# A change to a kernel

A Trainium2 kernel in raw Bass. Each change is traced through the code before it is run; then its result is given, and at the end why.

## The inputs

From the reference program:

~~~python
kernel_name = 'mk_adaln_d1_jaxref_r8_1b7f66'
_drawn_inputs = setup_inputs
def setup_inputs(seed: int=0):
    np.random.seed(seed)
    _w = jnp.asarray
    def _L0_attn_setup():
        import jax, jax.numpy as jnp
        import numpy as np
        B, T, C = (2, 256, 128)
        DIM, H = (128, 16)
        HD = DIM // H
        key = jax.random.key(seed)
        ks = jax.random.split(key, 6)
        s_in = 1.0 / np.sqrt(C)
        s_proj = 1.0 / np.sqrt(DIM)
        return {'x': jax.random.normal(ks[0], (B, T, C), dtype=jnp.float32), 'Wqkv': jax.random.normal(ks[1], (C, 3 * DIM), dtype=jnp.float32) * s_in, 'bqkv': jnp.zeros((3 * DIM,), dtype=jnp.float32), 'r_sigma': jnp.float32(0.1), 'Wproj': jax.random.normal(ks[2], (DIM, C), dtype=jnp.float32) * s_proj, 'bproj': jnp.zeros((C,), dtype=jnp.float32)}
    _L0_attn_in = _L0_attn_setup()
    def _L0_ffn_setup():
        import jax, jax.numpy as jnp
        import numpy as np
        B, T, D_IN, D_OUT = (4, 256, 128, 128)
        N_EXPERTS, N_ACTIVE = (8, 2)
        key = jax.random.key(seed)
        k1, k2, k3, k4, k5 = jax.random.split(key, 5)
        s_in = 1.0 / np.sqrt(D_IN)
        x = jax.random.normal(k1, (B, T, D_IN), dtype=jnp.float32)
        w_router = jax.random.uniform(k2, (N_EXPERTS, D_IN), jnp.float32, -s_in, s_in)
        b_router = jax.random.uniform(k3, (N_EXPERTS,), jnp.float32, -s_in, s_in)
        w_experts = jax.random.uniform(k4, (N_EXPERTS, D_OUT, D_IN), jnp.float32, -s_in, s_in)
        b_experts = jax.random.uniform(k5, (N_EXPERTS, D_OUT), jnp.float32, -s_in, s_in)
        return {'x': x, 'w_router': w_router, 'b_router': b_router, 'w_experts': w_experts, 'b_experts': b_experts}
    _L0_ffn_in = _L0_ffn_setup()
    _L0_c = _w((lambda *s: np.random.randn(*s).astype(np.float32) * 0.05)(16, 128))
    _L0_wmod = _w((lambda *s: np.random.randn(*s).astype(np.float32) * 0.05)(128, 6 * 128) * 128 ** (-0.5))
    _d = {'L0_attn_x': _L0_attn_in['x'], 'L0_attn_Wqkv': _L0_attn_in['Wqkv'], 'L0_attn_bqkv': _L0_attn_in['bqkv'], 'L0_attn_r_sigma': _L0_attn_in['r_sigma'], 'L0_attn_Wproj': _L0_attn_in['Wproj'], 'L0_attn_bproj': _L0_attn_in['bproj'], 'L0_ffn_w_router': _L0_ffn_in['w_router'], 'L0_ffn_b_router': _L0_ffn_in['b_router'], 'L0_ffn_w_experts': _L0_ffn_in['w_experts'], 'L0_ffn_b_experts': _L0_ffn_in['b_experts'], 'L0_c': _L0_c, 'L0_wmod': _L0_wmod}
    _x0 = _d['L0_attn_x']
    _d['L0_attn_x'] = jax.random.normal(jax.random.fold_in(jax.random.key(seed), 1), (16, 256, 128), dtype=_x0.dtype)
    del _x0
    return _d
def setup_inputs(seed=0):
    import zlib
    import numpy as np
    out = dict(_drawn_inputs(seed))
    spreads = {'L0_attn_bqkv': (0.0, 0.1), 'L0_attn_bproj': (0.0, 0.614)}
    factors = {'L0_ffn_b_experts': 8.0}
    for name, (base, spread) in spreads.items():
        noise = np.random.default_rng([zlib.crc32(name.encode()), seed]).standard_normal(out[name].shape)
        drawn = base * np.exp(spread * noise) if base else spread * noise
        out[name] = jnp.asarray(drawn.astype(out[name].dtype))
    for name, factor in factors.items():
        out[name] = (out[name] * factor).astype(out[name].dtype)
    return out
~~~

## The kernel

This version passes the check below. Parts that the changes do not touch are left out, as marked.

~~~python
from contextlib import ExitStack
import concourse.bass as bass
from concourse import mybir
F32 = mybir.dt.float32
F32R = mybir.dt.float32r
U32 = mybir.dt.uint32
ALU = mybir.AluOpType
ACT = mybir.ActivationFunctionType
AX = mybir.AxisListType
LN_EPS = 1e-5
GATE_MIN = 0.25
def adaln_block(nc, x, w_qkv, b_qkv, sigma, w_proj, b_proj, w_router, b_router, w_experts, b_experts, cond, w_mod, out):
    NB, T, C = x.shape
    P = 128
    NT = T // P
    NE = w_router.shape[0]
    HD = 8
    H = C // HD
    R = 4
    G = H // R
    ROWS = P // R
    VH = 40
    NC = 4
    EC = NE // NC
    STEPS = NE * NT
    NQKV = 3 * C
    NN = 2 * R * 2 * G
    xv = x.rearrange("b (p t) c -> b p (t c)", t=NT)
    ov = out.rearrange("b (p t) c -> b p (t c)", t=NT)
    rb_dram = nc.dram_tensor("rb_rows", [NB, 3 * C], F32).ap()
    with ExitStack() as ctx:
        def sb(name, shape, dt=F32):
            return ctx.enter_context(nc.sbuf_tensor(name, shape, dt))
        def sem(name):
            return ctx.enter_context(nc.semaphore(name))
        scores = ctx.enter_context(nc.psum_tensor("scores", [P, R, NT * T], F32))
        att_ps = ctx.enter_context(nc.psum_tensor("att_ps", [P, 512], F32))
        ffn_ps = ctx.enter_context(nc.psum_tensor("ffn_ps", [P, 512], F32))
        mid_ps = ctx.enter_context(nc.psum_tensor("mid_ps", [P, 512], F32))
        qkv_ps = ctx.enter_context(nc.psum_tensor("qkv_ps", [P, 512], F32))
        x_all = sb("x_all", [P, NB, NT * C])
        rb_all = sb("rb_all", [P, NB, 3 * C])
# ... lines 43 to 98 left out
        logit = sb("logit", [P, NT, NE])
        top = sb("top", [P, NT, NE])
        topi = sb("topi", [P, NT, NE], U32)
        eq = sb("eq", [P, NT, 2, NE])
        mask = sb("mask", [P, 2, NT, 2, NE], F32R)
        mask_t = sb("mask_t", [2 * NE, T], F32R)
        acc = sb("acc", [P, 2, NT, C])
        gated = sb("gated", [P, 2, NT * C])
        prod = sb("prod", [P, NE, NT, C])
        ld_c = sem("ld_c")
        ld_mod = sem("ld_mod")
        ld_gate = sem("ld_gate")
        ld_x = sem("ld_x")
# ... lines 112 to 152 left out
        be_ok = sem("be_ok")
# ... lines 154 to 164 left out
        h1_ok = sem("h1_ok")
# ... lines 166 to 195 left out
        r_ps = sem("r_ps")
        logit_ok = sem("logit_ok")
        top_ok = sem("top_ok")
        topi_ok = sem("topi_ok")
        eq_ok = sem("eq_ok")
        mask_ok = sem("mask_ok")
        m_ps = sem("m_ps")
        m_sb = sem("m_sb")
        b_ps = sem("b_ps")
        acc_init = sem("acc_init")
        f_ps = sem("f_ps")
        acc_step = sem("acc_step")
        gated_ok = sem("gated_ok")
        res_ok = sem("res_ok")
        prod_ok = sem("prod_ok")
        sum_ok = sem("sum_ok")
        last_ps = sem("last_ps")
        last_step = sem("last_step")
        last_ok = sem("last_ok")
        def has(b):
            return 0 <= b < NB
        def f_bank(b, c):
            if b <= NB - 4:
                return (qkv_ps, ffn_ps, att_ps if b < NB - 4 else qkv_ps, ffn_ps)[c][:, :]
            if b == NB - 3:
                return (qkv_ps, ffn_ps)[c % 2][:, :]
            if b == NB - 2:
                return (qkv_ps[:, :], scores[:, 0, :], scores[:, 1, :], scores[:, 3, :])[c]
            return (ffn_ps[:, :], att_ps[:, :], qkv_ps[:, :], scores[:, 1, :])[c]
        def x_bank(b):
            return qkv_ps[:, 0:T] if b < 2 else mid_ps[:, T:2 * T]
        def v_bank(b):
            return qkv_ps if b > 0 else ffn_ps
        def p_bank(b):
            return mid_ps if b < NB - 1 else scores[:, 2, :]
        def b_bank(b):
            return mid_ps[:, 0:NT * C] if b < NB - 1 else scores[:, 2, 0:NT * C]
        def norm_tile(b):
            return (slice(0, NN), slice(0, T)) if b == 0 else (slice(0, P), slice(0, P))
        def stacked(b):
            return 16 * (7 * (b // 2 + 1) - (2 if b % 2 == 0 else 0))
        def steps(b, n):
            return STEPS * b + n - (STEPS // 2 if b == NB - 1 else 0)
        hl_f = hl[:, :, :].bitcast(F32)
# ... lines 240 to 299 left out
        def _(pool):
            nc.gpsimd.memset(ident[:, :], 0.0).then_inc(ident_z, 1)
            pool.wait_ge(ident_z, 1)
            nc.gpsimd.affine_select(out=ident[:, :], in_=ident[:, :], compare_op=ALU.not_equal, fill=1.0, base=0,
                                    pattern=[[-1, P]], channel_multiplier=1).then_inc(ident_ok, 1)
            nc.gpsimd.memset(expo[:, :], -0.5).then_inc(expo_ok, 1)
            nc.gpsimd.memset(eps[:, :], LN_EPS * C).then_inc(expo_ok, 1)
            nc.gpsimd.iota(slot_e[:, :, :, :], [[0, NT], [0, 2], [1, NE]], base=0, channel_multiplier=0,
                           allow_small_or_imprecise_dtypes=True).then_inc(slot_ok, 1)
            pool.wait_ge(expo_ok, 2)
            pool.wait_ge(cols_ok, 1)
            def preset(par, half):
                nc.gpsimd.tensor_copy(st[:, par, :, half * T:(half + 1) * T],
                                      ones_col[:, half:half + 1].unsqueeze(1).broadcast_to([P, G, T])).then_inc(st_ok[par], 1)
            def rsqrt(n, b, par, bn, ve_ok, rstd_ok):
                pool.wait_ge(bn, b + 1)
                nc.gpsimd.tensor_tensor(ve[:, n, :], stats[:, n, par, 2:6:3], eps[:, :], ALU.add).then_inc(ve_ok, 1)
                pool.wait_ge(ve_ok, b + 1)
                nc.gpsimd.tensor_tensor(rstd[:, n, :], ve[:, n, :], expo[:, :], ALU.pow).then_inc(rstd_ok, 1)
            def normalise(b, par):
                pool.wait_ge(rstd1, b + 1)
                for t in range(NT):
                    i = nc.gpsimd.tensor_scalar(xn[:, par, t * C:(t + 1) * C], x_all[:, b, t * C:(t + 1) * C],
                                                stats[:, 0, par, 3 * t + 1:3 * t + 2], rstd[:, 0, t:t + 1], ALU.subtract, ALU.mult)
                i.then_inc(xn_ok, 1)
            def gate(b):
                par = b % 2
                pool.wait_ge(acc_step, STEPS * (b + 1))
                nc.gpsimd.tensor_tensor(gated[:, par, :].rearrange("p (t c) -> p t c", t=NT), acc[:, par, :, :],
                                        rb_all[:, b, 2 * C:3 * C].unsqueeze(1).broadcast_to([P, NT, C]), ALU.mult).then_inc(gated_ok, 1)
                pool.wait_ge(gated_ok, b + 1)
                nc.gpsimd.tensor_tensor(x_all[:, b, :], x_all[:, b, :], gated[:, par, :], ALU.add).then_inc(res_ok, 1)
            def weigh(k):
                par = k % 2
                pool.wait_ge(ld_rb[par], 16 * (k // 2 + 1))
                if k == 0:
                    pool.wait_ge(ld_proj, 16)
                else:
                    pool.wait_ge(proj_ps, k)
                nc.gpsimd.tensor_tensor(wg[:, :], wproj_sb[:, :], rb_all[:, k, 0:C], ALU.mult).then_inc(wg_ok, 1)
                xs = x_all[:, k, :].rearrange("p (t c) -> p t c", t=NT)
                nc.gpsimd.tensor_tensor(xs, xs, rb_all[:, k, C:2 * C].unsqueeze(1).broadcast_to([P, NT, C]), ALU.add).then_inc(xp_ok, 1)
            def step(k):
                par = k % 2
                if k < 0:
                    rsqrt(0, k + 2, par, bn1, ve1, rstd1)
                    if k == -1:
                        normalise(k + 2, par)
                        pool.wait_ge(norm_ok, 1)
                        preset(1, 0)
                        preset(1, 1)
# ... lines 351 to 365 left out
            def tail():
                b = NB - 1
                rsqrt(1, b, b % 2, bn2, ve2, rstd2)
                pool.wait_ge(x2n_ok, NB)
                gate(b - 2)
                pool.wait_ge(h2_hi_ok, NB)
                nc.gpsimd.tensor_tensor(h2_lo[:, b % 2, :], h2[:, :], h2_hi[:, b % 2, :].bitcast(F32), ALU.subtract).then_inc(h2_parts, 1)
                q = (b - 1) % 2
                wide = gated[:, q, :].rearrange("p (t c) -> p t c", t=NT)
                for e in range(1, NE // 2):
                    pool.wait_ge(prod_ok, e + 1)
                    if e > 1:
                        pool.wait_ge(sum_ok, e - 1)
                    nc.gpsimd.tensor_tensor(wide, wide if e > 1 else prod[:, 0, :, :], prod[:, e, :, :], ALU.add).then_inc(sum_ok, 1)
                pool.wait_ge(acc_step, steps(b, 0))
                pool.wait_ge(sum_ok, NE // 2 - 1)
                nc.gpsimd.tensor_tensor(wide, wide, acc[:, q, :, :], ALU.add).then_inc(sum_ok, 1)
                pool.wait_ge(sum_ok, NE // 2)
                nc.gpsimd.tensor_tensor(wide, wide, rb_all[:, b - 1, 2 * C:3 * C].unsqueeze(1).broadcast_to([P, NT, C]), ALU.mult).then_inc(gated_ok, 1)
                pool.wait_ge(gated_ok, b)
                nc.gpsimd.tensor_tensor(x_all[:, b - 1, :], x_all[:, b - 1, :], gated[:, q, :], ALU.add).then_inc(res_ok, 1)
            preset(0, 0)
            for k in range(-2, NB):
# ... lines 389 to 391 left out
        def _(act):
# ... lines 393 to 396 left out
            act.wait_ge(ct_ps, 1)
            nc.scalar.activation(silu_t[:, 0, :], ffn_ps[:, 0:NB], ACT.Exp, scale=-1.0).then_inc(c_exp, 1)
            def preset():
                act.wait_ge(cols_ok, 1)
                nc.scalar.copy(st[:, 0, :, T:2 * T], ones_col[:, 1:2].unsqueeze(1).broadcast_to([P, G, T])).then_inc(st_ok[0], 1)
            def weights():
                act.wait_ge(ld_qkv, 16)
                for a in range(2):
                    i = nc.scalar.copy(wqk_sb[:, a, :].rearrange("p (r d g) -> p r d g", r=R, d=HD),
                                       wqkv_sb[:, a * C:(a + 1) * C].rearrange("p (r g d) -> p r d g", r=R, g=G))
                i.then_inc(wqk_ok, 1)
            def high_parts():
                act.wait_ge(qkf_ok, 1)
                nc.scalar.copy(hl[:, 0:4:2, :], qkf[:, :, :]).then_inc(hi_ok, 1)
            def norm_high(b):
                act.wait_ge(n_ps, b + 1)
                nc.scalar.copy(norm_hi[norm_tile(b)], qkv_ps[norm_tile(b)]).then_inc(nh_ok, 1)
            def first_low_rows():
                act.wait_ge(lo_ok, 1)
                act.wait_ge(st_ok[0], 2)
                nc.scalar.dma_start(st_f[2:P:4, 0, :, :], hl_f[:, 1:3, :]).then_inc(st_in[0], 16)
            def first_norm_rows():
                act.wait_ge(norm_ok, 1)
                nc.scalar.dma_start(st_f[3:P:16, 0, :, 0:T], np_f[0:NN // 2, :]).then_inc(st_in[0], 16)
            def exp(k, g, half):
                n = G * k + g
                act.wait_ge((qk_a, qk_b)[half], n + 1)
                if k > 0:
                    act.wait_ge(pv_done, n - G + 1)
                nc.scalar.activation(probs[:, g, 2 * half:2 * half + 2, :], scores[:, 2 * half:2 * half + 2, :], ACT.Exp,
                                     scale=two_sigma).then_inc((exp_a, exp_b)[half], 1)
            def start_acc(b):
                act.wait_ge(b_ps, b + 1)
                if b >= 2:
                    act.wait_ge(gated_ok, b - 1)
                nc.scalar.copy(acc[:, b % 2, :, :].rearrange("p t c -> p (t c)"), b_bank(b)).then_inc(acc_init, 1)
            def heads_out(b):
                act.wait_ge(pv_done, G * (b + 1))
                nc.scalar.copy(o_sb[:, :], att_ps[:, 0:T]).then_inc(o_ok, 1)
            def second_norm(b):
                act.wait_ge(x2t_ps, b + 1)
                if b > 0:
                    act.wait_ge(h2_parts, b)
                nc.scalar.activation(h2[:, :], mid_ps[:, 0:T], ACT.Identity, bias=shift_col[:, 1, b:b + 1],
                                     scale=scale_col[:, 1, b:b + 1]).then_inc(h2_ok, 1)
            def mask_rows(b):
                act.wait_ge(m_ps, b + 1)
                nc.scalar.copy(mask_t[:, :], mid_ps[0:2 * NE, 0:T]).then_inc(m_sb, 1)
            def step(k):
                if has(k):
# ... lines 447 to 450 left out
                if k == -1:
# ... lines 452 to 458 left out
                    act.wait_ge(ld_be, 32)
                    nc.scalar.copy(be_hi[:, :], be_sb[:, :]).then_inc(be_hi_ok, 1)
                if has(k):
                    exp(k, 1, 0)
                    exp(k, 1, 1)
                if has(k + 1) and k >= 0:
                    norm_high(k + 1)
                if has(k):
                    exp(k, 2, 0)
                    exp(k, 2, 1)
                if has(k - 2):
                    start_acc(k - 2)
                if has(k):
                    exp(k, 3, 0)
                    exp(k, 3, 1)
                if has(k + 2):
                    act.wait_ge(xt_ps, k + 3)
                    if k == -2:
                        act.wait_ge(mod_sb, 2)
                    nc.scalar.activation(h1[:, :], x_bank(k + 2), ACT.Identity, bias=shift_col[:, 0, k + 2:k + 3],
                                         scale=scale_col[:, 0, k + 2:k + 3]).then_inc(h1_ok, 1)
                if has(k - 1):
                    second_norm(k - 1)
            def last():
                b = NB - 1
                exp(b, 0, 0)
                exp(b, 0, 1)
                heads_out(b - 1)
                exp(b, 1, 0)
                exp(b, 1, 1)
                mask_rows(b - 2)
                exp(b, 2, 0)
                start_acc(b - 2)
                exp(b, 2, 1)
                second_norm(b - 1)
                exp(b, 3, 0)
                exp(b, 3, 1)
# ... lines 496 to 523 left out
        def _(dve):
            v = nc.vector
            def columns():
                v.tensor_reduce(ones_col[:, 0:1], ident[:, 11:P:16], AX.X, ALU.add)
                v.tensor_reduce(ones_col[:, 1:2], ident[:, 3:P:16], AX.X, ALU.add).then_inc(cols_ok, 1)
# ... lines 529 to 547 left out
            def first_parts():
                dve.wait_ge(qkf_ok, 1)
                v.tensor_tensor(sq[:, :, :], qkf[:, :, :], qkf[:, :, :], ALU.mult).then_inc(sq_ok, 1)
                dve.wait_ge(hi_ok, 1)
                v.tensor_tensor(hl[:, 1:4:2, :], qkf[:, :, :], hl_f[:, 0:4:2, :], ALU.subtract).then_inc(lo_ok, 1)
# ... lines 553 to 569 left out
            def gate_rows():
# ... lines 571 to 578 left out
                dve.wait_ge(ld_bp, 16)
                v.tensor_tensor(rb16[:, 0:C], g_up[:, 0, :], g_down[:, 0, :], ALU.add).then_inc(g_step, 1)
                v.tensor_tensor(rb16[:, 2 * C:3 * C], g_up[:, 1, :], g_down[:, 1, :], ALU.add).then_inc(gates_ok, 1)
                dve.wait_ge(g_step, 5)
                v.tensor_tensor(rb16[:, C:2 * C], rb16[:, 0:C], bp16[:, :], ALU.mult).then_inc(gates_ok, 1)
            def expert_weights(half):
                if half == 0:
# ... lines 586 to 588 left out
                else:
                    v.tensor_copy(we_t[:, 512:2 * 512], mid_ps[:, :]).then_inc(wet_sb, 1)
                    dve.wait_ge(be_hi_ok, 1)
                    dve.wait_ge(nw_ok, 3)
                    v.scalar_tensor_tensor(be_parts[:, :], be_hi[:, :].bitcast(F32), be_col[0:2 * NE, :], be_sb[:, :], ALU.mult, ALU.add).then_inc(be_ok, 1)
            def ln_stats(n, b, par, done):
                v.bn_stats(stats[:, n, par, :], x_all[:, b, :].rearrange("p (t c) -> p c t", t=NT)).then_inc(done, 1)
            def experts(b, c):
                q = b % 2
                bank = f_bank(b, c)
                dve.wait_ge(f_ps, NC * b + c + 1)
                for e in range(EC):
                    for t in range(NT):
                        j = NT * (EC * (c if b != NB - 2 else c - NC // 2) + e) + t
                        y = bank[:, (t * EC + e) * C:(t * EC + e + 1) * C]
                        m = mask[:, q, t, 0, EC * c + e:EC * c + e + 1].bitcast(F32)
                        if j < NT and b == NB - 1:
                            dve.wait_ge(gated_ok, b - 1)
                            dve.wait_ge(mask_ok, b + 1)
                            v.tensor_scalar(acc[:, q, t, :], y, m, None, ALU.mult).then_inc(acc_step, 1)
                            continue
                        if j < NT:
                            dve.wait_ge(acc_init, b + 1)
                        else:
                            dve.wait_ge(acc_step, steps(b, j - NT + 1))
                        v.scalar_tensor_tensor(acc[:, q, t, :], y, m, acc[:, q, t, :], ALU.mult, ALU.add).then_inc(acc_step, 1)
            def queries_keys(b):
                dve.wait_ge(qk_ps, b + 1)
                if b == 0:
                    dve.wait_ge(bqk_ok, 1)
                v.tensor_tensor(qkf[:, :, :], qkv_ps[:, :].rearrange("p (a n) -> p a n", a=2),
                                bqk_col[:, :].unsqueeze(2).broadcast_to([P, 2, T]), ALU.add).then_inc(qkf_ok, 1)
            def high_parts(b):
                dve.wait_ge(st_in[(b - 1) % 2], stacked(b - 1))
                v.tensor_tensor(hl[:, 0:4:2, :], qkv_ps[:, :].rearrange("p (a n) -> p a n", a=2),
                                bqk_col[:, :].unsqueeze(2).broadcast_to([P, 2, T]), ALU.add).then_inc(hi_ok, 1)
            def norm_rows(b):
                dve.wait_ge(n_ps, b + 1)
                if b == 0:
                    v.tensor_copy(norm_hi[norm_tile(b)], qkv_ps[norm_tile(b)]).then_inc(nh_ok, 1)
                dve.wait_ge(nh_ok, b + 1)
                if b == 0:
                    dve.wait_ge(nw_ok, 3)
                tile = norm_tile(b)
                v.scalar_tensor_tensor(norm_parts[tile], norm_hi[tile].bitcast(F32), lo_col[tile[0], :], qkv_ps[tile],
                                       ALU.mult, ALU.add).then_inc(norm_ok, 1)
            def values(b):
                dve.wait_ge(v_ps, b + 1)
                if b == 1:
                    dve.wait_ge(vpad1_ok, 1)
                v.tensor_tensor(vpad[:, b % 2, :, :, 0:HD],
                                v_bank(b)[:, 0:NT * C].rearrange("p (t h d) -> p t h d", t=NT, d=HD),
                                bq_all[:, 2 * C:3 * C].rearrange("p (h d) -> p h d", d=HD).unsqueeze(1).broadcast_to([P, NT, H, HD]),
                                ALU.add).then_inc(v_ok, 1)
            def first_residual(b):
                dve.wait_ge(proj_ps, b + 1)
                dve.wait_ge(xp_ok, b + 1)
                v.tensor_tensor(x_all[:, b, :], p_bank(b)[:, 0:NT * C], x_all[:, b, :], ALU.add).then_inc(x1_ok, 1)
            def second_stats(b):
                dve.wait_ge(x1_ok, b + 1)
                ln_stats(1, b, b % 2, bn2)
            def normalise(b):
                par = b % 2
                dve.wait_ge(rstd2, b + 1)
                for t in range(NT):
                    i = v.tensor_scalar(x2n[:, par, t * C:(t + 1) * C], x_all[:, b, t * C:(t + 1) * C],
                                        stats[:, 1, par, 3 * t + 1:3 * t + 2], rstd[:, 1, t:t + 1], ALU.subtract, ALU.mult)
                i.then_inc(x2n_ok, 1)
            def mask_rows(b):
                dve.wait_ge(m_ps, b + 1)
                v.tensor_copy(mask_t[:, :], mid_ps[0:2 * NE, 0:T]).then_inc(m_sb, 1)
            def split_h2(b):
                par = b % 2
                dve.wait_ge(h2_ok, b + 1)
                v.tensor_copy(h2_hi[:, par, :], h2[:, :]).then_inc(h2_hi_ok, 1)
                dve.wait_ge(h2_hi_ok, b + 1)
                v.tensor_tensor(h2_lo[:, par, :], h2[:, :], h2_hi[:, par, :].bitcast(F32), ALU.subtract).then_inc(h2_parts, 1)
            def choose(b):
                dve.wait_ge(r_ps, b + 1)
                if b == 0:
                    dve.wait_ge(ld_br, 16)
                    dve.wait_ge(slot_ok, 1)
                v.tensor_tensor(logit[:, :, :], mid_ps[:, 0:NT * NE].rearrange("p (t e) -> p t e", t=NT),
                                br_all[:, :].unsqueeze(1).broadcast_to([P, NT, NE]), ALU.add).then_inc(logit_ok, 1)
                dve.wait_ge(logit_ok, b + 1)
                for t in range(NT):
                    i = v.max(top[:, t, :], logit[:, t, :])
                i.then_inc(top_ok, 1)
                dve.wait_ge(top_ok, b + 1)
                for t in range(NT):
                    i = v.max_index(topi[:, t, :], top[:, t, :], logit[:, t, :])
                i.then_inc(topi_ok, 1)
                dve.wait_ge(topi_ok, b + 1)
                v.tensor_tensor(eq[:, :, :, :], slot_e[:, :, :, :], topi[:, :, 0:2].unsqueeze(3).broadcast_to([P, NT, 2, NE]),
                                ALU.is_equal).then_inc(eq_ok, 1)
                dve.wait_ge(eq_ok, b + 1)
                v.tensor_tensor(mask[:, b % 2, :, :, :], eq[:, :, 0:1, :].broadcast_to([P, NT, 2, NE]),
                                eq[:, :, 1:2, :].broadcast_to([P, NT, 2, NE]), ALU.add).then_inc(mask_ok, 1)
            def split_weights():
                dve.wait_ge(wet_sb, 1)
                v.tensor_copy(we_hi[:, :], we_t[:, :]).then_inc(we_hi_ok, 1)
                dve.wait_ge(we_hi_ok, 1)
                v.tensor_tensor(we_lo[:, :], we_t[:, :], we_hi[:, :].bitcast(F32), ALU.subtract).then_inc(we_ok, 1)
            def first_stats(b):
                if b <= 2:
                    dve.wait_ge((ld_x, ld_x0, ld_x1)[b], 16)
                elif b >= 4:
                    dve.wait_ge(ld_xb[b % 2], 16 * (b // 2 - 1))
                ln_stats(0, b, b % 2, bn1)
            def step(k):
# ... lines 699 to 725 left out
                        queries_keys(k + 1)
                        high_parts(k + 1)
                if has(k - 2):
                    choose(k - 2)
                if has(k - 3):
                    experts(k - 3, 2)
                if has(k + 1):
                    norm_rows(k + 1)
                if has(k - 1):
                    first_residual(k - 1)
                if has(k - 1):
                    second_stats(k - 1)
                if has(k + 2):
                    first_stats(k + 2)
                if has(k - 2):
                    mask_rows(k - 2)
                if has(k - 1):
                    normalise(k - 1)
                if has(k - 2):
                    split_h2(k - 2)
                if has(k + 1):
                    values(k + 1)
                if has(k - 3):
                    experts(k - 3, 3)
                if k == 0:
                    split_weights()
                if has(k - 2):
                    experts(k - 2, 0)
            def last():
                b = NB - 1
                experts(b - 3, 1)
                choose(b - 2)
                experts(b - 3, 2)
                first_residual(b - 1)
                second_stats(b - 1)
                split_h2(b - 2)
                normalise(b - 1)
                experts(b - 3, 3)
                experts(b - 2, 0)
                choose(b - 1)
                split_h2(b - 1)
                experts(b - 2, 1)
                experts(b - 2, 2)
            def tail():
                b = NB - 1
# ... lines 771 to 776 left out
                experts(b - 1, 3)
                experts(b, 0)
                experts(b, 1)
                par = b % 2
                dve.wait_ge(last_ps, 1)
                dve.wait_ge(acc_step, steps(b, STEPS // 2))
                wide = acc[:, par, :, :].rearrange("p t c -> p (t c)")
                v.tensor_tensor(wide, wide, b_bank(b), ALU.add).then_inc(last_step, 1)
                dve.wait_ge(last_step, 1)
                v.tensor_tensor(acc[:, par, :, :], acc[:, par, :, :], rb_all[:, b, 2 * C:3 * C].unsqueeze(1).broadcast_to([P, NT, C]),
                                ALU.mult).then_inc(last_step, 1)
                dve.wait_ge(last_step, 2)
                v.tensor_tensor(x_all[:, b, :], x_all[:, b, :], wide, ALU.add).then_inc(last_ok, 1)
            dve.wait_ge(ident_ok, 1)
            columns()
            v.memset(vpad[:, 0, :, :, :].rearrange("p t h w -> p (t h w)"), 0.0).then_inc(vpad_ok, 1)
# ... lines 793 to 797 left out
        def _(pe):
            def warm_up(n, w=P, bank=None):
                for _ in range(n):
                    pe.matmul(scores[:, R - 1, 0:w] if bank is None else bank[:, 0:w], ident[:, :], ident[:, 0:w], start=True, stop=True)
            def modulation():
# ... lines 803 to 805 left out
                pe.wait_ge(ld_c, 16)
                pe.transpose(ffn_ps[:, 0:NB], c_sb[:, :], ident[0:NB, 0:NB]).then_inc(ct_ps, 1)
                warm_up(3)
                pe.wait_ge(c_silu, 1)
# ... lines 810 to 830 left out
            def qk_scores(k, g):
                n = G * k + g
                par = k % 2
                if g == 0:
                    pe.wait_ge(st_in[par], stacked(k))
                if n > 0:
                    pe.wait_ge(exp_a, n)
                else:
                    pe.wait_ge(g_step, 4)
                for t in range(NT):
                    for r in range(R):
                        rows = slice(r * ROWS, (r + 1) * ROWS)
                        if t == 0 and r == 2 and n > 0:
                            pe.wait_ge(exp_b, n)
                        i = pe.matmul(scores[:, r, t * T:(t + 1) * T], st[rows, par, g, t * P:(t + 1) * P],
                                      st[rows, par, g, T:2 * T], start=True, stop=True)
                        if t == NT - 1 and r % 2 == 1:
                            i.then_inc((qk_a, qk_b)[r // 2], 1)
            def pv(b, g, halves=range(NT)):
                if 0 in halves:
                    pe.wait_ge(exp_a, G * b + g + 1)
                    pe.wait_ge(exp_b, G * b + g + 1)
                    if g == 0:
                        pe.wait_ge(v_ok, b + 1)
                        if b > 0:
                            pe.wait_ge(o_ok, b)
                            if 3 <= b < NB - 1:
                                pe.wait_ge(acc_step, STEPS * (b - 3) + 3 * EC * NT)
                        else:
                            pe.wait_ge(wr_sb_ok, 1)
                for t in halves:
                    for r in range(R):
                        heads = vpad[:, b % 2, t, r * G:(r + 1) * G, :].rearrange("p h w -> p (h w)")
                        i = pe.matmul(att_ps[r * ROWS:(r + 1) * ROWS, 0:T], heads[:, g * ROWS:(g + 1) * ROWS],
                                      probs[:, g, r, t * T:(t + 1) * T], start=(g == 0 and t == 0), stop=(g == G - 1 and t == NT - 1))
                if NT - 1 in halves:
                    i.then_inc(pv_done, 1)
            def strips(n=R):
                return [slice(j * (P // n), (j + 1) * (P // n)) for j in range(n)]
# ... lines 870 to 881 left out
            def values(b):
                if b > 0:
                    pe.wait_ge(norm_ok, b + 1)
                for t in range(NT):
                    tokens = h1[:, t * P:(t + 1) * P]
                    for m in strips():
                        i = pe.matmul(v_bank(b)[m, t * C:(t + 1) * C], tokens[:, m], wqkv_sb[:, 2 * C:3 * C], start=True, stop=True)
                i.then_inc(v_ps, 1)
            def norms(b):
                pe.wait_ge(sq_ok, b + 1)
                if b == 0:
                    pe.wait_ge(nw_ok, 3)
                else:
                    pe.wait_ge(hi_ok, b + 1)
                rows, tokens = norm_tile(b)
                n = tokens.stop
                for j in range(rows.stop // ROWS):
                    a, t = j % 2, j // 2
                    i = pe.matmul(qkv_ps[j * ROWS:(j + 1) * ROWS, tokens], nw[:, :, :, :].rearrange("p r i g -> p (r i g)"),
                                  sq[:, a, t * n:(t + 1) * n], start=True, stop=True)
                i.then_inc(n_ps, 1)
            def turn_x(b):
                pe.wait_ge(xn_ok, b + 1)
                if b == 1:
                    pe.wait_ge(v_ok, b)
                    pe.wait_ge(norm_ok, b)
                elif b > 3:
                    pe.wait_ge(acc_init, b - 3)
                for t in range(NT):
                    i = pe.transpose(x_bank(b)[:, t * P:(t + 1) * P], xn[:, b % 2, t * C:(t + 1) * C], ident[:, :])
                i.then_inc(xt_ps, 1)
            def project(b):
                pe.wait_ge(o_ok, b + 1)
                pe.wait_ge(wg_ok, b + 1)
                if b == 0:
                    pe.wait_ge(wet_sb, 1)
                elif b < NB - 1:
                    pe.wait_ge(logit_ok, b)
                for t in range(NT):
                    tokens = o_sb[:, t * P:(t + 1) * P]
                    for m in strips():
                        i = pe.matmul(p_bank(b)[m, t * C:(t + 1) * C], tokens[:, m], wg[:, :], start=True, stop=True)
                i.then_inc(proj_ps, 1)
            def turn_x2(b):
                pe.wait_ge(x2n_ok, b + 1)
                if b > 0:
                    pe.wait_ge(acc_init, b)
                for t in range(NT):
                    i = pe.transpose(mid_ps[:, t * P:(t + 1) * P], x2n[:, b % 2, t * C:(t + 1) * C], ident[:, :])
                i.then_inc(x2t_ps, 1)
            def router(b):
                pe.wait_ge(h2_ok, b + 1)
                for t in range(NT):
                    tokens = h2[:, t * P:(t + 1) * P]
                    for m in strips(R if b < NB - 1 else 1):
                        i = pe.matmul(mid_ps[m, t * NE:(t + 1) * NE], tokens[:, m], wr_t[:, :], start=True, stop=True)
                i.then_inc(r_ps, 1)
            def turn_mask(b):
                if b == 0:
                    pe.wait_ge(ident_r_ok, 1)
                pe.wait_ge(mask_ok, b + 1)
                if b < NB - 2:
                    pe.wait_ge(x1_ok, b + 2)
                for t in range(NT):
                    i = pe.transpose(mid_ps[0:2 * NE, t * P:(t + 1) * P].bitcast(F32R),
                                     mask[:, b % 2, t, :, :].rearrange("p a e -> p (a e)"), ident_r[:, :])
                i.then_inc(m_ps, 1)
            def expert_bias(b):
                pe.wait_ge(m_sb, b + 1)
                if b == 0:
                    pe.wait_ge(be_ok, 1)
                for t in range(NT):
                    i = pe.matmul(b_bank(b)[:, t * C:(t + 1) * C], mask_t[:, t * P:(t + 1) * P], be_parts[:, :],
                                  start=b < NB - 1 or t == 0, stop=b < NB - 1)
                if b < NB - 1:
                    i.then_inc(b_ps, 1)
            def last_sum():
                for e in range(NE // 2):
# ... lines 960 to 963 left out
            def experts(b, c):
                if c == 0:
                    pe.wait_ge(h2_parts, b + 1)
                    if b == 0:
                        pe.wait_ge(we_ok, 1)
                if b <= NB - 4 and c == 0:
                    pe.wait_ge(v_ok, b + 4)
                elif b <= NB - 4 and c == 2 and b < NB - 4:
                    pe.wait_ge(o_ok, b + 3)
                elif b <= NB - 4 and c == 1:
                    if b > 0:
                        pe.wait_ge(acc_step, steps(b, 0))
                elif b <= NB - 3:
                    pe.wait_ge(acc_step, steps(b, (c - 1) * EC * NT))
                elif b == NB - 2 and c == 0:
                    pe.wait_ge(acc_step, steps(b - 1, 3 * EC * NT))
                elif b == NB - 1 and c == 3:
                    pe.wait_ge(acc_step, steps(b - 1, EC * NT))
                for t in range(NT):
                    dst = f_bank(b, c)[:, t * EC * C:(t + 1) * EC * C]
                    hi, lo = h2_hi[:, b % 2, t * P:(t + 1) * P], h2_lo[:, b % 2, t * P:(t + 1) * P]
                    es = slice(c * EC * C, (c + 1) * EC * C)
                    pe.matmul(dst, hi, we_hi[:, es], start=True, stop=False)
                    pe.matmul(dst, lo, we_hi[:, es], start=False, stop=False)
                    i = pe.matmul(dst, hi, we_lo[:, es], start=False, stop=True)
                i.then_inc(f_ps, 1)
            def last_experts(part):
                b = NB - 1
                if part == 0:
                    pe.wait_ge(h2_hi_ok, b + 1)
                    pe.wait_ge(acc_step, steps(b - 1, 0))
                    pe.wait_ge(prod_ok, EC)
                else:
                    pe.wait_ge(h2_parts, b + 1)
# ... lines 998 to 1018 left out
            def step(k):
# ... lines 1020 to 1029 left out
                if has(k - 1):
                    pv(k - 1, 2, (1,))
                if has(k - 1):
                    pv(k - 1, 3)
                if has(k - 2):
                    router(k - 2)
                if has(k + 1):
                    norms(k + 1)
                qk_scores(k, 1)
                if k == 0:
                    pe.wait_ge(wr_sb_ok, 1)
                    warm_up(3, P, att_ps)
                if has(k - 3):
                    experts(k - 3, 2)
                    experts(k - 3, 3)
                if k == 0:
                    warm_up(2, P, att_ps)
                qk_scores(k, 2)
                if has(k - 1):
                    project(k - 1)
                pv(k, 0)
                if has(k + 1):
                    values(k + 1)
                if has(k - 2):
                    turn_mask(k - 2)
                pv(k, 1)
                if has(k - 2):
                    expert_bias(k - 2)
                qk_scores(k, 3)
                pv(k, 2, (0,))
                if has(k - 2):
                    experts(k - 2, 0)
                if has(k - 1):
                    turn_x2(k - 1)
                if has(k + 2):
                    turn_x(k + 2)
                if has(k - 2):
                    experts(k - 2, 1)
            def last():
                b = NB - 1
                qk_scores(b, 0)
                pv(b - 1, 2, (1,))
                router(b - 2)
                pv(b - 1, 3)
                experts(b - 3, 2)
                qk_scores(b, 1)
                project(b - 1)
                experts(b - 3, 3)
                turn_mask(b - 2)
                qk_scores(b, 2)
                pv(b, 0)
                expert_bias(b - 2)
                experts(b - 2, 0)
                turn_x2(b - 1)
                pv(b, 1)
                qk_scores(b, 3)
                router(b - 1)
                pv(b, 2)
                experts(b - 2, 1)
                experts(b - 2, 2)
                turn_mask(b - 1)
# ... lines 1091 to 1113 left out
_INS = ['L0_attn_x', 'L0_attn_Wqkv', 'L0_attn_bqkv', 'L0_attn_r_sigma', 'L0_attn_Wproj', 'L0_attn_bproj',
        'L0_ffn_w_router', 'L0_ffn_b_router', 'L0_ffn_w_experts', 'L0_ffn_b_experts', 'L0_c', 'L0_wmod']
def kernel(**inputs):
# ... lines 1117 to 1122 left out
    for name in _INS:
# ... lines 1124 to 1127 left out
        args.append(nc.dram_tensor(f"in_{name}_dram", a.shape, _mybir.dt.from_np(a.dtype), kind="ExternalInput").ap())
    shape = inputs['L0_attn_x'].shape
    args.append(nc.dram_tensor("out_dram", shape, _mybir.dt.float32, kind="ExternalOutput").ap())
# ... lines 1131 to 1134 left out
~~~

## The check

Each version is built for the chip and then run in the instruction-level simulator with its race detector on. The run must end, and the outputs must be finite and agree with the reference within bounds. A version can fail by a data race, a semaphore race, a deadlock, NaN or inf, wrong values, a read of memory that it has not written, or a refusal by the build. The simulator fills memory that was never written with NaN and refuses most reads of bytes that still belong to an earlier tile.

## Change 1, to the kernel above

~~~diff
--- before.py
+++ after.py
@@ -23,6 +23,8 @@
     NC = 4
     EC = NE // NC
     STEPS = NE * NT
+    HE = NE // 2
+    WIDE = NB - 3
     NQKV = 3 * C
     NN = 2 * R * 2 * G
     xv = x.rearrange("b (p t) c -> b p (t c)", t=NT)
@@ -102,7 +104,7 @@
         eq = sb("eq", [P, NT, 2, NE])
         mask = sb("mask", [P, 2, NT, 2, NE], F32R)
         mask_t = sb("mask_t", [2 * NE, T], F32R)
-        acc = sb("acc", [P, 2, NT, C])
+        acc = sb("acc", [P, 2, 2, NT, C])
         gated = sb("gated", [P, 2, NT * C])
         prod = sb("prod", [P, NE, NT, C])
         ld_c = sem("ld_c")
@@ -203,6 +205,8 @@
         m_sb = sem("m_sb")
         b_ps = sem("b_ps")
         acc_init = sem("acc_init")
+        bias_in = sem("bias_in")
+        both_ok = sem("both_ok")
         f_ps = sem("f_ps")
         acc_step = sem("acc_step")
         gated_ok = sem("gated_ok")
@@ -229,7 +233,11 @@
         def p_bank(b):
             return mid_ps if b < NB - 1 else scores[:, 2, :]
         def b_bank(b):
+            if b < WIDE:
+                return mid_ps[:, T:T + NT * C]
             return mid_ps[:, 0:NT * C] if b < NB - 1 else scores[:, 2, 0:NT * C]
+        def m_bank(b):
+            return ffn_ps[0:2 * NE, 0:T] if b < WIDE else mid_ps[0:2 * NE, 0:T]
         def norm_tile(b):
             return (slice(0, NN), slice(0, T)) if b == 0 else (slice(0, P), slice(0, P))
         def stacked(b):
@@ -324,8 +332,13 @@
                 i.then_inc(xn_ok, 1)
             def gate(b):
                 par = b % 2
+                wide = gated[:, par, :].rearrange("p (t c) -> p t c", t=NT)
                 pool.wait_ge(acc_step, STEPS * (b + 1))
-                nc.gpsimd.tensor_tensor(gated[:, par, :].rearrange("p (t c) -> p t c", t=NT), acc[:, par, :, :],
+                if b < WIDE:
+                    pool.wait_ge(bias_in, b + 1)
+                    nc.gpsimd.tensor_tensor(wide, acc[:, par, 0, :, :], acc[:, par, 1, :, :], ALU.add).then_inc(both_ok, 1)
+                    pool.wait_ge(both_ok, b + 1)
+                nc.gpsimd.tensor_tensor(wide, wide if b < WIDE else acc[:, par, 0, :, :],
                                         rb_all[:, b, 2 * C:3 * C].unsqueeze(1).broadcast_to([P, NT, C]), ALU.mult).then_inc(gated_ok, 1)
                 pool.wait_ge(gated_ok, b + 1)
                 nc.gpsimd.tensor_tensor(x_all[:, b, :], x_all[:, b, :], gated[:, par, :], ALU.add).then_inc(res_ok, 1)
@@ -379,7 +392,7 @@
                     nc.gpsimd.tensor_tensor(wide, wide if e > 1 else prod[:, 0, :, :], prod[:, e, :, :], ALU.add).then_inc(sum_ok, 1)
                 pool.wait_ge(acc_step, steps(b, 0))
                 pool.wait_ge(sum_ok, NE // 2 - 1)
-                nc.gpsimd.tensor_tensor(wide, wide, acc[:, q, :, :], ALU.add).then_inc(sum_ok, 1)
+                nc.gpsimd.tensor_tensor(wide, wide, acc[:, q, 0, :, :], ALU.add).then_inc(sum_ok, 1)
                 pool.wait_ge(sum_ok, NE // 2)
                 nc.gpsimd.tensor_tensor(wide, wide, rb_all[:, b - 1, 2 * C:3 * C].unsqueeze(1).broadcast_to([P, NT, C]), ALU.mult).then_inc(gated_ok, 1)
                 pool.wait_ge(gated_ok, b)
@@ -429,7 +442,7 @@
                 act.wait_ge(b_ps, b + 1)
                 if b >= 2:
                     act.wait_ge(gated_ok, b - 1)
-                nc.scalar.copy(acc[:, b % 2, :, :].rearrange("p t c -> p (t c)"), b_bank(b)).then_inc(acc_init, 1)
+                nc.scalar.copy(acc[:, b % 2, 0, :, :].rearrange("p t c -> p (t c)"), b_bank(b)).then_inc(acc_init, 1)
             def heads_out(b):
                 act.wait_ge(pv_done, G * (b + 1))
                 nc.scalar.copy(o_sb[:, :], att_ps[:, 0:T]).then_inc(o_ok, 1)
@@ -466,8 +479,6 @@
                 if has(k):
                     exp(k, 2, 0)
                     exp(k, 2, 1)
-                if has(k - 2):
-                    start_acc(k - 2)
                 if has(k):
                     exp(k, 3, 0)
                     exp(k, 3, 1)
@@ -597,6 +608,21 @@
                 q = b % 2
                 bank = f_bank(b, c)
                 dve.wait_ge(f_ps, NC * b + c + 1)
+                if b < WIDE:
+                    h, t = c // NT, c % NT
+                    if c == 0 and b >= 2:
+                        dve.wait_ge(both_ok, b - 1)
+                    for e in range(HE):
+                        j = HE * c + e
+                        y = bank[:, e * C:(e + 1) * C]
+                        m = mask[:, q, t, 0, HE * h + e:HE * h + e + 1].bitcast(F32)
+                        a = acc[:, q, e % 2, t, :]
+                        if h == 0 and e < 2:
+                            v.tensor_scalar(a, y, m, None, ALU.mult).then_inc(acc_step, 1)
+                        else:
+                            dve.wait_ge(acc_step, STEPS * b + j - 1)
+                            v.scalar_tensor_tensor(a, y, m, a, ALU.mult, ALU.add).then_inc(acc_step, 1)
+                    return
                 for e in range(EC):
                     for t in range(NT):
                         j = NT * (EC * (c if b != NB - 2 else c - NC // 2) + e) + t
@@ -605,13 +631,13 @@
                         if j < NT and b == NB - 1:
                             dve.wait_ge(gated_ok, b - 1)
                             dve.wait_ge(mask_ok, b + 1)
-                            v.tensor_scalar(acc[:, q, t, :], y, m, None, ALU.mult).then_inc(acc_step, 1)
+                            v.tensor_scalar(acc[:, q, 0, t, :], y, m, None, ALU.mult).then_inc(acc_step, 1)
                             continue
                         if j < NT:
-                            dve.wait_ge(acc_init, b + 1)
+                            dve.wait_ge(acc_init, b - WIDE + 1)
                         else:
                             dve.wait_ge(acc_step, steps(b, j - NT + 1))
-                        v.scalar_tensor_tensor(acc[:, q, t, :], y, m, acc[:, q, t, :], ALU.mult, ALU.add).then_inc(acc_step, 1)
+                        v.scalar_tensor_tensor(acc[:, q, 0, t, :], y, m, acc[:, q, 0, t, :], ALU.mult, ALU.add).then_inc(acc_step, 1)
             def queries_keys(b):
                 dve.wait_ge(qk_ps, b + 1)
                 if b == 0:
@@ -656,7 +682,12 @@
                 i.then_inc(x2n_ok, 1)
             def mask_rows(b):
                 dve.wait_ge(m_ps, b + 1)
-                v.tensor_copy(mask_t[:, :], mid_ps[0:2 * NE, 0:T]).then_inc(m_sb, 1)
+                v.tensor_copy(mask_t[:, :], m_bank(b)).then_inc(m_sb, 1)
+            def add_bias(b):
+                dve.wait_ge(b_ps, b + 1)
+                dve.wait_ge(acc_step, STEPS * (b + 1))
+                wide = acc[:, b % 2, 1, :, :].rearrange("p t c -> p (t c)")
+                v.tensor_tensor(wide, wide, b_bank(b), ALU.add).then_inc(bias_in, 1)
             def split_h2(b):
                 par = b % 2
                 dve.wait_ge(h2_ok, b + 1)
@@ -729,16 +760,16 @@
                     choose(k - 2)
                 if has(k - 3):
                     experts(k - 3, 2)
+                if has(k - 1):
+                    first_residual(k - 1)
                 if has(k + 1):
                     norm_rows(k + 1)
-                if has(k - 1):
-                    first_residual(k - 1)
                 if has(k - 1):
                     second_stats(k - 1)
                 if has(k + 2):
                     first_stats(k + 2)
-                if has(k - 2):
-                    mask_rows(k - 2)
+                if has(k - 3):
+                    add_bias(k - 3)
                 if has(k - 1):
                     normalise(k - 1)
                 if has(k - 2):
@@ -750,6 +781,7 @@
                 if k == 0:
                     split_weights()
                 if has(k - 2):
+                    mask_rows(k - 2)
                     experts(k - 2, 0)
             def last():
                 b = NB - 1
@@ -761,6 +793,7 @@
                 split_h2(b - 2)
                 normalise(b - 1)
                 experts(b - 3, 3)
+                add_bias(b - 3)
                 experts(b - 2, 0)
                 choose(b - 1)
                 split_h2(b - 1)
@@ -780,10 +813,10 @@
                 par = b % 2
                 dve.wait_ge(last_ps, 1)
                 dve.wait_ge(acc_step, steps(b, STEPS // 2))
-                wide = acc[:, par, :, :].rearrange("p t c -> p (t c)")
+                wide = acc[:, par, 0, :, :].rearrange("p t c -> p (t c)")
                 v.tensor_tensor(wide, wide, b_bank(b), ALU.add).then_inc(last_step, 1)
                 dve.wait_ge(last_step, 1)
-                v.tensor_tensor(acc[:, par, :, :], acc[:, par, :, :], rb_all[:, b, 2 * C:3 * C].unsqueeze(1).broadcast_to([P, NT, C]),
+                v.tensor_tensor(acc[:, par, 0, :, :], acc[:, par, 0, :, :], rb_all[:, b, 2 * C:3 * C].unsqueeze(1).broadcast_to([P, NT, C]),
                                 ALU.mult).then_inc(last_step, 1)
                 dve.wait_ge(last_step, 2)
                 v.tensor_tensor(x_all[:, b, :], x_all[:, b, :], wide, ALU.add).then_inc(last_ok, 1)
@@ -906,7 +939,8 @@
                     pe.wait_ge(v_ok, b)
                     pe.wait_ge(norm_ok, b)
                 elif b > 3:
-                    pe.wait_ge(acc_init, b - 3)
+                    if b > 4:
+                        pe.wait_ge(bias_in, b - 4)
                 for t in range(NT):
                     i = pe.transpose(x_bank(b)[:, t * P:(t + 1) * P], xn[:, b % 2, t * C:(t + 1) * C], ident[:, :])
                 i.then_inc(xt_ps, 1)
@@ -924,8 +958,10 @@
                 i.then_inc(proj_ps, 1)
             def turn_x2(b):
                 pe.wait_ge(x2n_ok, b + 1)
-                if b > 0:
-                    pe.wait_ge(acc_init, b)
+                if 2 <= b < WIDE + 2:
+                    pe.wait_ge(bias_in, b - 1)
+                if b > WIDE:
+                    pe.wait_ge(acc_init, b - WIDE)
                 for t in range(NT):
                     i = pe.transpose(mid_ps[:, t * P:(t + 1) * P], x2n[:, b % 2, t * C:(t + 1) * C], ident[:, :])
                 i.then_inc(x2t_ps, 1)
@@ -940,14 +976,19 @@
                 if b == 0:
                     pe.wait_ge(ident_r_ok, 1)
                 pe.wait_ge(mask_ok, b + 1)
-                if b < NB - 2:
+                if b < WIDE:
+                    if b > 0:
+                        pe.wait_ge(acc_step, steps(b, 0))
+                elif b < NB - 2:
                     pe.wait_ge(x1_ok, b + 2)
                 for t in range(NT):
-                    i = pe.transpose(mid_ps[0:2 * NE, t * P:(t + 1) * P].bitcast(F32R),
+                    i = pe.transpose(m_bank(b)[:, t * P:(t + 1) * P].bitcast(F32R),
                                      mask[:, b % 2, t, :, :].rearrange("p a e -> p (a e)"), ident_r[:, :])
                 i.then_inc(m_ps, 1)
             def expert_bias(b):
                 pe.wait_ge(m_sb, b + 1)
+                if b < WIDE:
+                    pe.wait_ge(h1_ok, min(b + 5, NB))
                 if b == 0:
                     pe.wait_ge(be_ok, 1)
                 for t in range(NT):
@@ -971,18 +1012,17 @@
                 elif b <= NB - 4 and c == 2 and b < NB - 4:
                     pe.wait_ge(o_ok, b + 3)
                 elif b <= NB - 4 and c == 1:
-                    if b > 0:
-                        pe.wait_ge(acc_step, steps(b, 0))
+                    pe.wait_ge(m_sb, b + 1)
                 elif b <= NB - 3:
                     pe.wait_ge(acc_step, steps(b, (c - 1) * EC * NT))
                 elif b == NB - 2 and c == 0:
                     pe.wait_ge(acc_step, steps(b - 1, 3 * EC * NT))
                 elif b == NB - 1 and c == 3:
                     pe.wait_ge(acc_step, steps(b - 1, EC * NT))
-                for t in range(NT):
-                    dst = f_bank(b, c)[:, t * EC * C:(t + 1) * EC * C]
+                for t in (c % NT,) if b < WIDE else range(NT):
+                    dst = f_bank(b, c) if b < WIDE else f_bank(b, c)[:, t * EC * C:(t + 1) * EC * C]
                     hi, lo = h2_hi[:, b % 2, t * P:(t + 1) * P], h2_lo[:, b % 2, t * P:(t + 1) * P]
-                    es = slice(c * EC * C, (c + 1) * EC * C)
+                    es = slice(c // NT * HE * C, (c // NT + 1) * HE * C) if b < WIDE else slice(c * EC * C, (c + 1) * EC * C)
                     pe.matmul(dst, hi, we_hi[:, es], start=True, stop=False)
                     pe.matmul(dst, lo, we_hi[:, es], start=False, stop=False)
                     i = pe.matmul(dst, hi, we_lo[:, es], start=False, stop=True)
@@ -1033,8 +1073,6 @@
                     pv(k - 1, 3)
                 if has(k - 2):
                     router(k - 2)
-                if has(k + 1):
-                    norms(k + 1)
                 qk_scores(k, 1)
                 if k == 0:
                     pe.wait_ge(wr_sb_ok, 1)
@@ -1042,22 +1080,22 @@
                 if has(k - 3):
                     experts(k - 3, 2)
                     experts(k - 3, 3)
+                    expert_bias(k - 3)
+                if has(k - 1):
+                    project(k - 1)
+                if has(k + 1):
+                    norms(k + 1)
                 if k == 0:
                     warm_up(2, P, att_ps)
                 qk_scores(k, 2)
-                if has(k - 1):
-                    project(k - 1)
                 pv(k, 0)
                 if has(k + 1):
                     values(k + 1)
-                if has(k - 2):
-                    turn_mask(k - 2)
                 pv(k, 1)
-                if has(k - 2):
-                    expert_bias(k - 2)
                 qk_scores(k, 3)
                 pv(k, 2, (0,))
                 if has(k - 2):
+                    turn_mask(k - 2)
                     experts(k - 2, 0)
                 if has(k - 1):
                     turn_x2(k - 1)
@@ -1075,6 +1113,7 @@
                 qk_scores(b, 1)
                 project(b - 1)
                 experts(b - 3, 3)
+                expert_bias(b - 3)
                 turn_mask(b - 2)
                 qk_scores(b, 2)
                 pv(b, 0)
~~~

### Trace

1. Hunks, in order:
- Constants: `HE = 4`; `WIDE = NB - 3 = 13`.
- `acc` gains a dimension of 2.
- New semaphores: `bias_in`, `both_ok`.
- For b < 13, `b_bank` becomes `mid_ps` columns 256:512, and `m_bank` is `ffn_ps[0:16, 0:256]`.
- Pool `gate` adds the two accumulators; `tail` reads index 0.
- ACT: `start_acc` writes index 0 and leaves `step`.
- DVE `experts`: a wide branch, and `acc_init` counted from `b - WIDE + 1`.
- DVE `mask_rows` reads `m_bank`; `add_bias` is new.
- DVE `step`: `first_residual` goes before `norm_rows`; `add_bias(k - 3)` takes the place of `mask_rows(k - 2)`, which goes before `experts(k - 2, 0)`.
- DVE `last`: `add_bias(b - 3)` after `experts(b - 3, 3)`. DVE `tail` uses index 0.
- PE: changed waits in `turn_x`, `turn_x2`, `turn_mask`, `expert_bias` and `experts`; wide matmuls; `expert_bias`, `project`, `norms` and `turn_mask` reordered in `step`; `expert_bias(b - 3)` added in `last`.

2. Constants. NB=16, NT=2, T=256, NE=8, EC=2, STEPS=16. `b <= NB - 4` and `b < WIDE` both mean b ≤ 12. The growth of `acc` is 2*2*128*4 = 2048 bytes per partition, which is small.

3. Wide matmuls. Chunk c covers t = c % 2 and experts 4*(c//2) to +3. For c=3, `es` is 512:1024 and t=1. The output is 512 fp32 columns, one full bank. The DVE side has h=1, t=1 and mask index 4+e, so it agrees with the weights. The slice in `acc` is `[q, e % 2, t]`. All four (e%2, t) slots get an initial `tensor_scalar` at h=0, e<2, in chunks 0 and 1, so nothing unwritten is read.

4. Step counts. j = 4c+e. The wait is 16b+j-1, which means steps 0..j-2 are done. The slot used at e was last used at e-2, which is covered. For chunk 2, e=0 (j=8) waits for 7 steps, so j=0 is done; that slot (0, t=0) was last used at j=2, also covered. Each chunk gives 4 increments and a batch gives 16, as before.

5. `acc_init`. Only b = 13 and 14 can now call `start_acc`. The printed call is `start_acc(b - 2)` = 13 in `last`, giving 1 = 13-13+1. Batch 14 does its ACT part in lines left out. `turn_x2(14)` waits for `acc_init` 1, which agrees.

6. `m_bank` in `ffn_ps`. `turn_mask(b)` waits for `acc_step` 16b, so chunk 3 of the previous batch has been read. `experts(b, 1)` overwrites `ffn_ps` only after `m_sb` b+1. On DVE, `mask_rows(k - 2)` follows `experts(k - 3, 3)`, and PE issues `turn_mask(k - 2)` before `experts(k - 2, 0)`. No cycle appears here. The F32R transpose into 16 partitions keeps its former form.

7. Moved `norms(k + 1)`. It now follows `project(k - 1)`, which needs `logit_ok` k-1, `o_ok` k and `wg_ok` k. DVE issues `choose(k - 2)` before both `first_residual(k - 1)` and `norm_rows(k + 1)`. PE issues `project` before `norms`, so the DVE order matches. ACT's `norm_high(k + 1)` comes after `exp(k, 1, *)`, which needs only `qk_scores(k, 1)`. The place of `heads_out(k - 1)` in ACT `step` is left out and no conclusion is drawn from it.

8. Can `add_bias(k - 3)` in DVE `step` ever pass its waits? Its lines are `dve.wait_ge(b_ps, b + 1)` and `dve.wait_ge(acc_step, STEPS * (b + 1))`. The first trip is k=3, b=0, which needs `b_ps` 1 and `acc_step` 16.
- `b_ps` 1: PE reaches `expert_bias(0)` in step 3 after `experts(0, 3)`. Its waits are `m_sb` 1 (DVE step 2), `h1_ok` 5 (ACT step 2) and `be_ok`. They do not depend on this DVE wait.
- `acc_step` 16: every printed increment before the tail comes from DVE `experts`. `experts(0, 0)` at the end of step 2 gives 4, chunk 1 gives 8 and `experts(k - 3, 2)` = (0, 2) gives 12.
- The last four belong to `experts(0, 3)`.

9. Where is `experts(0, 3)` issued on DVE? After the change the step order is `choose`, `experts(k - 3, 2)`, `first_residual`, `norm_rows`, `second_stats`, `first_stats`, `add_bias(k - 3)`, `normalise(k - 1)`, `split_h2(k - 2)`, `values(k + 1)`, `experts(k - 3, 3)`. The hunk stops at `split_h2`, and the next starts around `if k == 0: split_weights()`. The lines `if has(k - 3): experts(k - 3, 3)` between them are untouched. `experts(0, 3)` is therefore behind the wait on the same queue. The Trainium skill's PSUM page calls VectorE's queue strict FIFO, so nothing behind the wait can be reached.

10. Could a left-out line supply the four? Lines 699 to 725 of DVE `step` are not printed. They stand before `choose`, and the printed `experts(k - 3, 3)` stays at its later place. The passing code's exact counts, such as `gate` waiting for STEPS*(b+1), leave room for only 16 increments per batch. At the wait the count is 12 and the target is 16. In `last` the call does follow `experts(b - 3, 3)`, where 16*13 is reachable, but the run never gets there.

11. Consequences. DVE stops in step 3. Pool's `gate(0)` waits for `acc_step` 16 and `bias_in` 1; PE's `pv(3, 0)` asks only for 12 and passes. PE's `values(4)` may proceed, but `turn_mask(1)` needs `acc_step` 16 and stays shut. All engines end up waiting.

12. Remaining places: bank use in `mid_ps`. `expert_bias(k - 3)` writes columns 256:512 after `router(k - 2)`. Its waits (`m_sb` k-2, `h1_ok` k+2) and the preceding `experts(k - 3, 3)` wait for 8 steps do not name `logit_ok` k-1. `choose(k - 2)` reads `mid_ps` columns 0:16, in the same bank and quadrants, and no printed wait orders the two. The Trainium skill's PSUM page makes simultaneous access to one bank and quadrant a collision even for disjoint columns. Whether they overlap depends on timing. In `last`, `expert_bias(12)` against the read in `first_residual(14)`, and `turn_mask(13)` against `add_bias(12)`, are similar.

13. Weighing. The bank overlap of step 12 is possible from k=3 and depends on the schedule. The self-wait of steps 8 to 10 holds on every schedule: DVE waits at 12 for a 16 that only its own later instructions can give. The forecast is a deadlock at k=3, with a reported `mid_ps` bank race as the lesser possibility.

Verdict before the run: it deadlocks (chance of passing: 2 in 100).

### Result

The version failed with a data race.

~~~text
PsumBankConflict: PSUM bank conflict (core 0): PE WRITE(mid_ps) and the earlier DVE READ(mid_ps) both use PSUM bank 6, partitions 0-31, and nothing orders them: the earlier instruction is DVE instruction #86 and engine PE is only synchronized with DVE instructions through #83.
Prior Instruction I-1454 : DVE TensorTensor wait:S[r_ps]>=2 out=[dt.float32@logit_set:[[16, 128], [1, 16]]] in=[dt.float32@mid_ps_set:[[512, 128], [1, 16]], dt.float32@br_all_set:[[8, 128], [0, 2], [1, 8]]] op=AluOpType.add  update:S[logit_ok]++1
Current Instruction I-2994 :  PE Matmult wait:S[be_ok]>=1 out=[dt.float32@mid_ps_set+256:[[512, 128], [1, 128]]] in=[dt.float32r@be_parts_set:[[128, 16], [1, 128]], dt.float32r@mask_t_set:[[256, 16], [1, 128]]] start_tensor_calc=True stop_tensor_calc=True tile_size=(32, 128) tile_position=(0, 0) 
~~~

## Trying a fix

Step 12 found it: `expert_bias(0)`, the `be_ok` matmul, writes `mid_ps` columns from 256 while `choose(1)`, waiting for `r_ps` 2, reads 0:16; `logit_ok` 2 orders them. Its cases in `last` are mended too, as is the self-wait of steps 8 to 10.

~~~diff
--- before.py
+++ after.py
@@ -769,6 +769,4 @@
                 if has(k + 2):
                     first_stats(k + 2)
-                if has(k - 3):
-                    add_bias(k - 3)
                 if has(k - 1):
                     normalise(k - 1)
@@ -779,4 +777,6 @@
                 if has(k - 3):
                     experts(k - 3, 3)
+                if has(k - 3):
+                    add_bias(k - 3)
                 if k == 0:
                     split_weights()
@@ -982,4 +982,5 @@
                 elif b < NB - 2:
                     pe.wait_ge(x1_ok, b + 2)
+                    pe.wait_ge(bias_in, WIDE)
                 for t in range(NT):
                     i = pe.transpose(m_bank(b)[:, t * P:(t + 1) * P].bitcast(F32R),
@@ -990,4 +991,5 @@
                 if b < WIDE:
                     pe.wait_ge(h1_ok, min(b + 5, NB))
+                    pe.wait_ge(logit_ok, b + 2)
                 if b == 0:
                     pe.wait_ge(be_ok, 1)
@@ -1112,7 +1114,7 @@
                 experts(b - 3, 2)
                 qk_scores(b, 1)
+                expert_bias(b - 3)
                 project(b - 1)
                 experts(b - 3, 3)
-                expert_bias(b - 3)
                 turn_mask(b - 2)
                 qk_scores(b, 2)
~~~

`logit_ok` b+2 comes from `choose(b + 1)`, already fed by `router(b + 1)`, and `project` asks for the same count, so no cycle appears. `add_bias` now follows the last four `acc_step` increments and still precedes `mask_rows`, which overwrites `mask_t`. In `last`, the bias precedes `project(14)`, and `turn_mask(13)` waits for `bias_in` 13. The risk left is another bank order or a cycle through left-out lines, likely in Pool or PE; a pass is favoured. Chance of passing: 77 in 100.

The patched version passed the check.

The run confirms that the five hunks together pass; none was tested alone, and the patched version was not run on a chip. The patch cures the fault and keeps the wide split. It adds order in `last`: `project(14)` now stands behind the waits of `expert_bias(12)`, and `turn_mask(13)` behind `add_bias(12)`, which follows `normalise(14)` and `experts(12, 3)` on DVE. The printed lines show no further place to mend.

## Why change 1 failed

The deciding rule, in the message and in the Trainium skill's PSUM page, is that two engines must be kept apart by bank and quadrant, not by address. Before the change, `m_sb` came from a `mask_rows(k - 2)` placed after `choose(k - 2)`, so it covered the read. That page measures real overlap as an error with wrong data, so a run on a chip would go wrong whenever the two meet.

The trace in hindsight. Step 13 ranked wrongly. It took step 12's "Whether they overlap depends on timing", which holds for real accesses, as a condition for the report. The checker asks for an ordering, and a missing one needs no real overlap. Step 8 itself showed that the waits of `expert_bias(0)` do not depend on the wait in `add_bias(0)`, and `choose(1)` stands before `add_bias(0)` on DVE. The unordered write therefore runs before the self-wait can become a final deadlock, and the race had to come first.

The self-wait of steps 8 to 10 stands in the failing version's printed order, but no run reached it. The patched version lacks it, because `experts(k - 3, 3)` now precedes `add_bias(k - 3)`.

Step 7 says that `exp(k, 1, *)` needs only `qk_scores(k, 1)`. For k > 0 it also has `act.wait_ge(pv_done, n - G + 1)`, which asks for `pv(k - 1, 1)`. PE issues that in its step k-1, so the slip changes no conclusion.

Step 12's other pairs were left as "similar". Both were unordered in the printed lines (not run). The patched version closes them. `expert_bias(b - 3)` now precedes `project(b - 1)` in `last`, so `first_residual(14)`, through `proj_ps`, follows it. `turn_mask(13)` now waits for `bias_in` 13, given by `add_bias(12)`.

To carry over. When a PSUM access is moved, recheck which accesses of other engines to the same bank and quadrants its waits, and theirs, still order, whatever the columns. Between a missing order and a deadlock, ask whether the unordered instruction must run before the deadlock can close; if so, the race is met first.
